# A change to a kernel

A Trainium2 kernel in raw Bass. Each change is traced through the code before it is run; then its result is given, and at the end why.

## The inputs

From the reference program:

~~~python
kernel_name = 'mk_macaron_d1_jaxref_r8_b83ca2'
~~~

The reference program's inputs, by name, type and shape:

~~~text
L0_attn_x: float32 [2, 1024, 256]
L0_attn_wq: float32 [256, 16, 128]
L0_attn_wk: float32 [256, 16, 128]
L0_attn_wv: float32 [256, 16, 128]
L0_attn_wo: float32 [16, 128, 256]
L0_ffn_gate_w: float32 [8, 256]
L0_ffn_w_up: float32 [704, 256]
L0_ffn_w_gate: float32 [704, 256]
L0_ffn_w_down: float32 [256, 704]
L0_ffn_up_A: float32 [8, 16, 256]
L0_ffn_up_B: float32 [8, 704, 16]
L0_ffn_gate_A: float32 [8, 16, 256]
L0_ffn_gate_B: float32 [8, 704, 16]
L0_ffn_down_A: float32 [8, 16, 704]
L0_ffn_down_B: float32 [8, 256, 16]
~~~

## The kernel

This version passes the check below. Parts that the changes do not touch are left out, as marked.

~~~python
from contextlib import ExitStack
import numpy as np
import concourse.bass as bass
from concourse import mybir
ALU = mybir.AluOpType
ACT = mybir.ActivationFunctionType
AX = mybir.AxisListType
F32 = mybir.dt.float32
F32R = mybir.dt.float32r
BF16 = mybir.dt.bfloat16
U32 = mybir.dt.uint32
I32 = mybir.dt.int32
ds = bass.ds
P = 128
BATCH, SEQ, D = 2, 1024, 256
TOKENS = BATCH * SEQ
TILES = TOKENS // P
SEQ_TILES = SEQ // P
KT = D // P
CHUNK = 512
CHUNKS = TOKENS // CHUNK
CT = CHUNK // P
HEADS, HD = 16, 128
PAIRS = HEADS // 2
EXPERTS, RANK, HIDDEN = 8, 16, 704
ER = EXPERTS * RANK
FULL = HIDDEN // P
TAIL = HIDDEN - FULL * P
# ... lines 29 to 34 left out
BASE_TILES = 2 * FULL + 1
LORA_TILES = 2 * FULL + 2
OFF_A = 0
OFF_ROUTE = OFF_A + KT * 2 * ER
OFF_BASE = OFF_ROUTE + KT * EXPERTS
OFF_LORA = OFF_BASE + KT * BASE_TILES * P
OFF_DOWN_A = OFF_LORA + LORA_TILES * P
# ... lines 42 to 65 stand in the diff
RAW_OF = {"k": 0, "q": 1, "v": 2, "o": 2}
def tile_groups(i):
    first = 1 - i % 2
# ... lines 69 to 74 left out
def build(nc, x_in, ffn_w, expand_w, attn_w, rope_w, out):
    with ExitStack() as ctx:
        def sem(name):
            return ctx.enter_context(nc.semaphore(name))
        def sbuf(stack, name, shape, dt=F32):
            return stack.enter_context(nc.sbuf_tensor(name, shape, dt))
        x_sb = sbuf(ctx, "x_sb", [P, TILES, D])
        xnT_h = sbuf(ctx, "xnT_h", [P, KT, TOKENS], F32R)
        xnT_l = sbuf(ctx, "xnT_l", [P, KT, TOKENS], F32R)
        ident = sbuf(ctx, "ident", [P, P])
        causal = sbuf(ctx, "causal", [P, SEQ], BF16)
        stats = sbuf(ctx, "stats", [P, 2, CT, 6])
        mean_var = sbuf(ctx, "mean_var", [P, 2, CT, 2])
# ... lines 88 to 107 stand in the diff
            base_gate = sbuf(st, "base_gate", [P, 2, CHUNK])
            up_act = sbuf(st, "up_act", [P, 2, CHUNK])
            hid = sbuf(st, "hid", [P, 2, CHUNK])
            hid_h = sbuf(st, "hid_h", [P, 2, 2, CHUNK], F32R)
# ... lines 112 to 117 left out
            top8 = sbuf(st, "top8", [P, TILES, 8])
            top_at = sbuf(st, "top_at", [P, TILES, 8], U32)
            top_f = sbuf(st, "top_f", [P, TILES, 2])
            expert_i = sbuf(st, "expert_i", [P, EXPERTS], I32)
            expert_f = sbuf(st, "expert_f", [P, EXPERTS])
            part = sbuf(st, "part", [P, 3, 2 * BATCH])
            whole = sbuf(st, "whole", [P, 2, 2 * BATCH])
            route = sbuf(st, "route", [P, TILES, 2])
# ... lines 126 to 137 stand in the diff
            v_l = sbuf(st, "v_l", [P, BATCH, SEQ_TILES, 256], F32R)
# ... lines 139 to 147 stand in the diff
            row_sum = sbuf(st, "row_sum", [P, 4])
            inv_sum = sbuf(st, "inv_sum", [P, 4])
        x_loaded = [sem(f"x_loaded{c}") for c in range(CHUNKS)]
        consts_made = sem("consts_made")
        w_loaded = [sem(f"w_loaded{i}") for i in range(PIECES)]
        expand_loaded = sem("expand_loaded")
# ... lines 154 to 160 stand in the diff
        ln_rstd = sem("ln_rstd")
        xn_ready = sem("xn_ready")
        xn_turned = sem("xn_turned")
        xn_high = sem("xn_high")
        xnT_ready = sem("xnT_ready")
        logitsT_done = sem("logitsT_done")
        logitsT_kept = sem("logitsT_kept")
        logits_ready = sem("logits_ready")
        route_chain = sem("route_chain")
# ... lines 170 to 182 left out
        base_done = sem("base_done")
# ... lines 184 to 206 left out
        wa_ready = {k: sem(f"w{k}_ready") for k in KINDS}
# ... lines 208 to 214 left out
        proj_ready = sem("proj_ready")
        v_done = sem("v_done")
        v_high = sem("v_high")
        v_ready = sem("v_ready")
        scores_done = sem("scores_done")
        max_done = sem("max_done")
        exp_done = sem("exp_done")
# ... lines 222 to 225 left out
        pT_ready = sem("pT_ready")
# ... lines 227 to 230 left out
        y_added = sem("y_added")
        stored = sem("stored")
        def need(eng, semaphore, count):
            if not isinstance(count, int) or count > 0:
                eng.wait_ge(semaphore, count)
        def low(eng, dst, src, high):
            return eng.tensor_tensor(dst, src, high.bitcast(F32), ALU.subtract)
        def logitsT(c):
            return (base_up, base_gate)[c // 2][0:EXPERTS, c % 2, :]
        def rope_low_part(eng, index, u, k):
            eng.wait_ge(proj_high, index + 1)
# ... lines 242 to 247 stand in the diff
            return ds(CHUNK * c, CHUNK)
        def w_a(w, kt, gate):
            at = OFF_A + kt * 2 * ER + gate * ER
            return w[:, at:at + ER]
        def w_route(w, kt):
            at = OFF_ROUTE + kt * EXPERTS
            return w[:, at:at + P]
        def w_base(w, kt, tile):
            at = OFF_BASE + (kt * BASE_TILES + tile) * P
            return w[:, at:at + P]
        def w_lora(w, tile):
            at = OFF_LORA + tile * P
            return w[:, at:at + P]
        def w_down_a(w, m):
            at = OFF_DOWN_A + m * ER
            return w[:, at:at + ER]
        def w_down(w, m):
            at = OFF_DOWN + m * D
# ... lines 266 to 322 left out
        def _(sp):
            def load_ffn():
                for n in range(PIECES):
                    at = slice(n * PIECE, (n + 1) * PIECE)
# ... lines 327 to 337 left out
            for c in range(CHUNKS):
                sp.dma_start(chunk_tiles(c), x_view[c]).then_inc(x_loaded[c], 16)
            load_ffn()
            sp.wait_ge(base_done, BASE_TILES * CHUNKS)
            load(0, "k")
            load(0, "q")
            sp.dma_start(rope[:], rope_w).then_inc(rope_loaded, 16)
            sp.wait_ge(lora_done, 2 * LORA_TILES * CHUNKS - 2 * CHUNKS)
            load(0, "v")
            sp.wait_ge(wa_ready["v"], 1)
# ... lines 348 to 354 stand in the diff
                sp.dma_start(out_view[c], chunk_tiles(c)).then_inc(stored, 16)
            sp.wait_ge(stored, 16 * CHUNKS)
        @block.gpsimd
        def _(pool):
            pool.memset(ident[:], 0.0).then_inc(consts_made, 1)
            pool.memset(causal[:], 0.0).then_inc(consts_made, 1)
            pool.memset(minus_half[:], -0.5).then_inc(consts_made, 1)
# ... lines 362 to 367 left out
            def layer_norm(n, k=0):
                pool.wait_ge(ln_var, n + 1)
                pool.tensor_tensor(rstd[:, k], var_eps[:, k], minus_half[:], ALU.pow).then_inc(ln_rstd, 1)
            def split_ffn(f, n):
                pool.wait_ge(w_high, SPLITS * f + n + 1)
# ... lines 373 to 382 stand in the diff
                for s in range(2):
                    pool.wait_ge(um_high, 4 * g + 3 + s)
                    if s == 0:
                        need(pool, lora_done, 22 * g)
                    low(pool, um_l[:, 2 + s], (up_act, hid)[s][:, 1], um_h[:, 2 + s])\
                        .then_inc(um_ready2, 1)
                for m in range(HT):
                    rows = P if m < FULL else TAIL
                    for j in range(2 if m < FULL else 1):
# ... lines 392 to 394 left out
                        if m == 0 and j == 0 and f == 0 and not first:
                            layer_norm(c + 3)
                    if m < FULL:
# ... lines 398 to 411 stand in the diff
            def rope_sin(index, ch):
                pool.wait_ge(proj_swapped, index + 1)
                need(pool, proj_rot, index)
                pool.tensor_tensor(rot_sin[:], swapped[:], rope[:, 1, 512 * ch:512 * ch + 512], ALU.mult)\
                    .then_inc(proj_sin, 1)
            def attention(p, first, last):
                for t in range(STEPS + (DRAIN_STEPS if last else 0)):
                    q, s = tile_at(p, t - 1)
                    if s < STEPS and not (first and t == 0):
                        n = P * (s % SEQ_TILES + 1)
                        pool.wait_ge(inv_done, STEPS * q + s + 1)
# ... lines 423 to 425 left out
                    side = side_work(p, t, first, last)
                    if side and side[0] == "proj":
                        rope_sin(side[2], side[3] // 2)
# ... lines 429 to 434 stand in the diff
                rope_sin(k, k // 2)
                if k == 0:
                    layer_norm(2 * CHUNKS - 1)
# ... lines 438 to 447 left out
        def _(act):
            def split_ffn(f, n):
                act.wait_ge(w_loaded[n // 2], 16 * (f + 1))
                at = slice(n * SPLIT, (n + 1) * SPLIT)
                act.activation(w_h[:, at], w_in[:, at], ACT.Copy).then_inc(w_high, 1)
# ... lines 453 to 462 stand in the diff
                act.activation(maskT_h[:], ps[:, BU, :], ACT.Copy).then_inc(mask_high, 1)
                for e in range(EX_C2 + 1):
                    act.wait_ge(spread_done, 6 * g + e + 1)
                    act.activation(spread[:, e], ps[:, SPREAD_BANKS[e], :], ACT.Copy).then_inc(spread_kept, 1)
                    for s in ((), (), (), (0,), (1,), (2, 3))[e]:
                        act.wait_ge(um_raw, 4 * g + s + 1)
                        act.activation(um_h[:, s], (up_act, hid)[s % 2][:, s // 2], ACT.Copy).then_inc(um_high, 1)
                for m in range(HT):
                    rows = P if m < FULL else TAIL
                    act.wait_ge(base_done, 11 * g + (2 * m + 1 if m > 0 else 2))
# ... lines 473 to 476 left out
                    act.activation(base_up[0:rows, m % 2], ps[0:rows, BU, :], ACT.Copy).then_inc(base_up_kept, 1)
                    for j in range(2):
                        act.wait_ge(up_summed, 12 * g + 2 * m + j + 1)
                        act.activation(up_act[0:rows, j], up_act[0:rows, j], ACT.Silu).then_inc(up_act_done, 1)
# ... lines 481 to 483 left out
                        act.activation(hid_h[0:rows, m % 2, j], hid[0:rows, j], ACT.Copy).then_inc(hid_high, 1)
                    act.wait_ge(mixed_done, 6 * g + m + 1)
                    act.activation(mixed_h[0:rows, m % 2], mixed[0:rows], ACT.Copy).then_inc(mixed_high, 1)
# ... lines 487 to 505 stand in the diff
            def split_pair(kind, p):
                act.wait_ge(wa_loaded[kind], 16 * (p + 1))
# ... lines 508 to 529 left out
            def attention(p, first, last):
                for t in range(STEPS + (DRAIN_STEPS if last else 0)):
                    tile = tile_of_step(p, t, T_LAG + 1, first)
                    if tile:
# ... lines 534 to 536 left out
                        for n, (slot, count) in enumerate(tile_groups(i)):
                            act.wait_ge(turned, groups_before(q, s) + n + 1)
                            bank = T_BANK + (GROUPS_AT[i] + n) % 2
# ... lines 540 to 546 left out
                    if chunk:
                        u, c, index, _, _ = chunk
                        dst = oA_h[:, 256 * c:256 * c + 256] if u % 2 == 0 else oB_h[:, c % 2]
# ... lines 550 to 554 left out
                    if t < STEPS:
                        view, a, n = score_view(t % 2, t % SEQ_TILES)
                        act.wait_ge(max_done, STEPS * p + t + 1)
                        if not (first and t < 4):
                            act.wait_ge(turned, groups_through(*tile_at(p, t - 4)))
                        act.activation(probs[t % 4][:, 0:a * n].rearrange("p (a n) -> p a n", a=a), view, ACT.Exp,
                                       bias=neg_max[:, t % 4:t % 4 + 1], scale=-1.0,
                                       accum_out=row_sum[:, t % 4:t % 4 + 1]).then_inc(exp_done, 1)
# ... lines 563 to 566 left out
                    if t == 17 and not last:
                        split_pair("v", p + 1)
                    if t == 21 and not last:
# ... lines 570 to 576 stand in the diff
            swap_halves(0, 0)
            for k in range(4):
# ... lines 579 to 588 left out
            attention(PAIRS - 1, False, True)
            ffn(1)
        @block.vector
# ... lines 592 to 599 stand in the diff
                    ins = dve.bn_aggr(mean_var[:, k, tt, :], stats[:, k, tt, :])
# ... lines 601 to 620 stand in the diff
                    dve.wait_ge(route_chain, steps[0])
# ... lines 622 to 637 stand in the diff
                for b in range(BATCH):
                    ins = dve.tensor_reduce(part[:, 0, 2 * b:2 * b + 2],
                                            top8[:, of_batch(b), 0:2].rearrange("p t j -> p j t"), AX.X, ALU.max)
# ... lines 641 to 667 left out
            def update_x(g, c, f):
                for k in range(2):
                    dve.wait_ge(out_done, 2 * g + (k + 1))
                    tiles = x_sb[:, ds(CT * c + 2 * k, 2), :].rearrange("p a d -> p (a d)")
                    dve.scalar_tensor_tensor(out=tiles, in0=ps[:, OUT0 + k, :], scalar=0.5, in1=tiles,
                                             op0=ALU.mult, op1=ALU.add).then_inc(x_updated, 1)
            def ffn_chunk(g, c, f, first):
# ... lines 675 to 688 left out
                for m in range(HT):
# ... lines 690 to 727 left out
                    if m == FULL:
                        dve.wait_ge(hid_high, 12 * g + 12)
                        low(dve, hid_l[0:rows, m % 2, 1], hid[0:rows, 1], hid_h[0:rows, m % 2, 1]).then_inc(tail_ready, 1)
                        dve.wait_ge(mixed_high, 6 * g + 6)
                        low(dve, mixed_l[0:rows, m % 2], mixed[0:rows], mixed_h[0:rows, m % 2]).then_inc(tail_ready, 1)
# ... lines 733 to 739 left out
                dve.tensor_tensor(base_gate[:, 0], base_gate[:, 0], base_gate[:, 1], ALU.add).then_inc(dm_raw, 1)
# ... lines 741 to 765 stand in the diff
                    ffn_chunk(c + 4 * f, c, f, False)
                update_x(4 * f + 3, CHUNKS - 1, f)
            def split_pair(kind, p):
                dve.wait_ge(wa_high[kind], p + 1)
                low(dve, wa_l[kind][:].rearrange("p a b -> p (a b)"), w_raw[RAW_OF[kind]][:],
                    wa_h[kind][:].rearrange("p a b -> p (a b)")).then_inc(wa_ready[kind], 1)
# ... lines 772 to 776 left out
            def rope_sum(index, k):
                dve.wait_ge(proj_cos, index + 1)
                dve.wait_ge(proj_sin, index + 1)
                dve.tensor_tensor(rot[:, k % 2], rot[:, k % 2], rot_sin[:], ALU.add).then_inc(proj_rot, 1)
# ... lines 781 to 784 left out
            def invert_sum(p, t, first):
                tile = tile_of_step(p, t, 1, first)
                if tile:
# ... lines 788 to 793 stand in the diff
                    if y:
                        b, c, index, _ = y
                        tiles = x_sb[:, SEQ_TILES * b + 2 * c:SEQ_TILES * b + 2 * c + 2, :].rearrange("p a d -> p (a d)")
                        dve.wait_ge(y_done, index + 1)
                        need(dve, y_added, index - 3)
                        dve.tensor_tensor(tiles, ps[:, MISC_BANK, :], tiles, ALU.add).then_inc(y_added, 1)
# ... lines 800 to 813 left out
                    if tile:
# ... lines 815 to 817 left out
                        for n, (slot, count) in enumerate(tile_groups(i)):
                            dve.wait_ge(pT_high, groups_before(q, s) + n + 1)
                            bank = T_BANK + (GROUPS_AT[i] + n) % 2
# ... lines 821 to 829 left out
                    if chunk:
# ... lines 831 to 834 left out
                        low(dve, l, ps[:, PV_BANK, 0:256], h).then_inc(o_ready, 1)
# ... lines 836 to 839 left out
                    if t == 17 and not last:
                        split_pair("v", p + 1)
                    if t == 21 and not last:
# ... lines 843 to 848 stand in the diff
            dve.wait_ge(rope_loaded, 16)
            rope_cos(0, 0, 0)
            dve.wait_ge(x_updated, 2 * CHUNKS)
# ... lines 852 to 858 stand in the diff
            split_pair("v", 0)
# ... lines 860 to 872 left out
        def _(pe):
            def product(dst, w, x, start, stop, skip=False):
                pe.matmul(dst, w[0], x[0], start=start, stop=False, skip_group_check=skip)
                pe.matmul(dst, w[0], x[1], start=False, stop=False, skip_group_check=skip)
# ... lines 877 to 891 stand in the diff
                for kt in range(KT):
                    product(ps[:, LOGIT_BANKS[c], :], (w_route(w_h, kt), w_route(w_l, kt)), xnT(kt, chunk_cols(c)), kt == 0, False)
# ... lines 894 to 905 stand in the diff
                pe.wait_ge(dm_ready, g + 1)
                for tt in range(CT):
                    cols = slice(P * tt, P * tt + P)
                    ins = product(ps[:, OUT0 + tt // 2, D * (tt % 2):D * (tt % 2) + D], (dm_h[:, cols], dm_l[:, cols]),
# ... lines 910 to 926 stand in the diff
                need(pe, base_gate_kept, 12 * g)
# ... lines 928 to 939 stand in the diff
                    if e >= 3:
                        pe.wait_ge(spread_kept, 6 * g + e - 2)
                    pe.matmul(ps[:, bank, :], expand[:, e], maskT_h[:], start=True, stop=False)
                    pe.matmul(ps[:, bank, :], expand[:, e], maskT_l[:], start=False, stop=True).then_inc(spread_done, 1)
# ... lines 944 to 971 left out
                for m in range(HT):
# ... lines 973 to 976 left out
                    if m < FULL:
# ... lines 978 to 985 left out
                        for j in range(2):
                            if m == 0:
# ... lines 988 to 993 stand in the diff
                            if m > 0 or j > 0:
                                pe.wait_ge(gate_summed, 12 * g + 2 * m + j)
                            lora(L1, FULL + m, 2 * j + 1).then_inc(lora_done, 1)
# ... lines 997 to 1000 left out
                    else:
                        base(BU, 2 * FULL)
                        down(m - 2)
                        for j in range(2):
                            pe.wait_ge((up_summed, gate_summed)[j], 12 * g + 2 * m)
                            lora(L0 + j, 2 * FULL, 2 * j, True, False)
                            lora(L0 + j, 2 * FULL + 1, 2 * j + 1, False, True).then_inc(lora_done, 1)
# ... lines 1008 to 1011 left out
                down(HT - 1)
# ... lines 1013 to 1027 stand in the diff
                    ffn_chunk(c + 4 * f, c, f, False)
                down_b(4 * f + 3)
            bank_user = [None]
            def misc_bank_free():
                if bank_user[0]:
                    kind, index = bank_user[0]
                    pe.wait_ge({"proj": proj_swapped, "v": v_ready, "o": y_added}[kind], index + 1)
                else:
                    pe.wait_ge(xnT_ready, KT * 2 * CHUNKS)
            def project(index, u, k, bank=MISC_BANK):
                kind = "kq"[k % 2]
                h, l = wa_h[kind], wa_l[kind]
                head, b, at = u % 2, u // 2, 512 * (k // 2)
                cols = slice(SEQ * b + at, SEQ * b + at + 512)
# ... lines 1042 to 1099 left out
            def weigh(u, c, index, q, s, first_unit):
# ... lines 1101 to 1110 left out
                for slot in range(slots):
                    kt = 2 * c + 1 - slot
# ... lines 1113 to 1116 left out
            def project_out(b, c, index, q):
# ... lines 1118 to 1121 left out
                for half in range(2):
                    at = slice(256 * c + P * half, 256 * c + P * half + P)
# ... lines 1124 to 1130 left out
            def attention(p, first, last):
                bank_user[0] = None if first else ("v", 8 * p + 3)
                for t in range(STEPS + (DRAIN_STEPS if last else 0)):
# ... lines 1134 to 1140 left out
                    if y:
                        project_out(*y)
# ... lines 1143 to 1154 stand in the diff
            attention(PAIRS - 1, False, True)
            ffn(1)
def pack_ffn(gate_w, w_up, w_gate, w_down, up_A, up_B, gate_A, gate_B, down_A, down_B):
# ... lines 1158 to 1165 left out
    up, gate = w_up.T, w_gate.T
    base = np.concatenate([up[:, :cut], gate[:, :cut], up[:, cut:], gate[:, cut:]], axis=1)
# ... lines 1168 to 1219 left out
~~~

## The check

Each version is built for the chip and then run in the instruction-level simulator with its race detector on. The run must end, and the outputs must be finite and agree with the reference within bounds. A version can fail by a data race, a semaphore race, a deadlock, NaN or inf, wrong values, a read of memory that it has not written, or a refusal by the build. The simulator fills memory that was never written with NaN and refuses most reads of bytes that still belong to an earlier tile.

## Change 1, to the kernel above

~~~diff
--- before.py
+++ after.py
@@ -42,24 +42,31 @@
 OFF_DOWN = OFF_DOWN_A + HT * ER
 OFF_DOWN_B = OFF_DOWN + HT * D
 FFN_COLS = OFF_DOWN_B + D
-DVE_SPLITS = 4
+EARLY_SPLITS = 6
 PIECES = 5
 PIECE = FFN_COLS // PIECES
 SPLITS = 2 * PIECES
 SPLIT = FFN_COLS // SPLITS
 assert SPLIT * SPLITS == FFN_COLS
 MASK_ROWS = 4 * EXPERTS
+ROUTE_CHAIN, ROUTE_MAX, ROUTE_SHIFTED, ROUTE_SUMMED = 12, 6, 7, 8
 EX_M1, EX_CM1, EX_M2, EX_CM2, EX_C1, EX_C2 = range(6)
 EX_COLS = 6 * P
 BU, BG, L0, L1, D1, D2, OUT0, OUT1 = range(8)
 SPREAD_BANKS = [BU, D1, D2, BU, D1, D2]
+LN_BANKS = [(BU, BG), (L0, L1), (D1, D2), (OUT0, OUT1)]
 LOGIT_BANKS = [BU, BG, D2, BU]
+TURNED_BANKS = [D1, D1, D1, OUT0]
 T_BANK, PV_BANK, MISC_BANK = 4, 6, 7
 UNITS = 4
 STEPS = UNITS * SEQ_TILES
 T_LAG, PV_LAG, OUT_LAG = 2, 5, 8
 ROPE_LAG = 2
 DRAIN_STEPS = OUT_LAG + 1
+EARLY_NORMS = 3
+STATS_AT, STATS_STEP = [-11, -6, 6], [1, 1, 0]
+NORM_AT, TURN_AT = [-1, 2, 7], [2, 3, 8]
+SPLIT_AT, DRAIN_SPLITS = 3, 5
 GROUPS_AT = [0, 1, 2, 3, 4, 6, 8, 10]
 UNIT_GROUPS = 12
 KINDS = ["v", "k", "q", "o"]
@@ -88,20 +95,21 @@
         var_eps = sbuf(ctx, "var_eps", [P, 2, CT])
         rstd = sbuf(ctx, "rstd", [P, 2, CT])
         minus_half = sbuf(ctx, "minus_half", [P, CT])
+        table_scratch = sbuf(ctx, "table_scratch", [P, 1])
         ps = ctx.enter_context(nc.psum_tensor("ps", [P, 8, 512], F32))
         with ExitStack() as st:
             w_in = sbuf(st, "w_in", [P, FFN_COLS])
         with ExitStack() as st:
             w_l = sbuf(st, "w_l", [P, FFN_COLS], F32R)
             expand_raw = sbuf(st, "expand_raw", [P, EX_COLS])
+            xn = sbuf(st, "xn", [P, CT, D])
+            spread = sbuf(st, "spread", [P, 6, CHUNK])
             w_h = sbuf(st, "w_h", [P, FFN_COLS], F32R)
             expand = sbuf(st, "expand", [P, 6, P], F32R)
-            xn = sbuf(st, "xn", [P, CT, D])
             cm = sbuf(st, "cm", [P, TILES, MASK_ROWS])
             cm_pad = sbuf(st, "cm_pad", [P, CT, P])
             maskT_h = sbuf(st, "maskT_h", [P, CHUNK], F32R)
             maskT_l = sbuf(st, "maskT_l", [P, CHUNK], F32R)
-            spread = sbuf(st, "spread", [P, 6, CHUNK])
             um_h = sbuf(st, "um_h", [P, 4, CHUNK], F32R)
             um_l = sbuf(st, "um_l", [P, 4, CHUNK], F32R)
             base_up = sbuf(st, "base_up", [P, 2, CHUNK])
@@ -126,12 +134,17 @@
         with ExitStack() as st:
             rope = sbuf(st, "rope", [P, 2, SEQ])
             w_raw = [sbuf(st, f"w_raw{i}", [P, 512]) for i in range(3)]
-            wa_h = {k: sbuf(st, f"w{k}_h", [P, 2, 256], F32R) for k in KINDS}
-            wa_l = {k: sbuf(st, f"w{k}_l", [P, 2, 256], F32R) for k in KINDS}
+            wa_h = {k: sbuf(st, f"w{k}_h", [P, 2, 256], F32R) for k in "vkq"}
+            wa_l = {k: sbuf(st, f"w{k}_l", [P, 2, 256], F32R) for k in "vkq"}
+            swapped = sbuf(st, "swapped", [P, 512])
+            rot = sbuf(st, "rot", [P, 2, 512])
+            rot_sin = sbuf(st, "rot_sin", [P, 512])
             qT_h = sbuf(st, "qT_h", [P, 2, SEQ], F32R)
             qT_l = sbuf(st, "qT_l", [P, 2, SEQ], F32R)
             kT_h = sbuf(st, "kT_h", [P, 2, SEQ], F32R)
             kT_l = sbuf(st, "kT_l", [P, 2, SEQ], F32R)
+            wa_h["o"] = sbuf(st, "wo_h", [P, 2, 256], F32R)
+            wa_l["o"] = sbuf(st, "wo_l", [P, 2, 256], F32R)
             oA_h = sbuf(st, "oA_h", [P, SEQ], F32R)
             oA_l = sbuf(st, "oA_l", [P, SEQ], F32R)
             v_h = sbuf(st, "v_h", [P, BATCH, SEQ_TILES, 256], F32R)
@@ -139,9 +152,6 @@
             pT_h = [sbuf(st, f"pT_h{i}", [P, 6 + 2 * i, 256], F32R) for i in range(2)]
             pT_l = [sbuf(st, f"pT_l{i}", [P, 6 + 2 * i, 256], F32R) for i in range(2)]
             probs = [sbuf(st, f"probs{i}", [P, P * (SEQ_TILES - 3 + i)]) for i in range(4)]
-            swapped = sbuf(st, "swapped", [P, 512])
-            rot = sbuf(st, "rot", [P, 2, 512])
-            rot_sin = sbuf(st, "rot_sin", [P, 512])
             oB_h = sbuf(st, "oB_h", [P, 2, 256], F32R)
             oB_l = sbuf(st, "oB_l", [P, 2, 256], F32R)
             neg_max = sbuf(st, "neg_max", [P, 4])
@@ -154,7 +164,6 @@
         expand_ready = sem("expand_ready")
         w_high = sem("w_high")
         w_ready = sem("w_ready")
-        w_ready_dve = sem("w_ready_dve")
         ln_stats = sem("ln_stats")
         ln_aggr = sem("ln_aggr")
         ln_var = sem("ln_var")
@@ -242,6 +251,9 @@
             h, l = ((kT_h, kT_l), (qT_h, qT_l))[k % 2]
             cols = slice(512 * (k // 2), 512 * (k // 2) + 512)
             low(eng, l[:, u % 2, cols], rot[:, k % 2], h[:, u % 2, cols]).then_inc(proj_ready, 1)
+        def xn_of(c):
+            return spread[:, 0:2].rearrange("p a (b d) -> p (a b) d", d=D) if c % 2 else xn
+        xn_last = probs[3][:].rearrange("p (a d) -> p a d", a=CT)
         def chunk_tiles(c):
             return x_sb[:, ds(CT * c, CT), :]
         def chunk_cols(c):
@@ -348,7 +360,9 @@
             load(0, "o")
             with sp.Fori(1, PAIRS) as p:
                 load_pair(p)
-            sp.wait_ge(y_added, 8 * PAIRS)
+            sp.wait_ge(proj_ready, UNITS * 4 * PAIRS)
+            sp.wait_ge(v_done, 2 * 4 * PAIRS)
+            sp.wait_ge(wa_ready["o"], PAIRS)
             load_ffn()
             with sp.Fori(0, CHUNKS) as c:
                 sp.wait_ge(x_updated, 2 * c + (2 * CHUNKS + 2))
@@ -373,10 +387,10 @@
                 at = slice(n * SPLIT, (n + 1) * SPLIT)
                 low(pool, w_l[:, at], w_in[:, at], w_h[:, at]).then_inc(w_ready, 1)
             def router(f):
-                pool.wait_ge(route_chain, 10 * f + 4)
+                pool.wait_ge(route_chain, ROUTE_CHAIN * f + ROUTE_MAX)
                 pool.partition_all_reduce(whole[:, 0, :], part[:, 0, :], P, bass.bass_isa.ReduceOp.max)\
                     .then_inc(route_whole, 1)
-                pool.wait_ge(route_chain, 10 * f + 6)
+                pool.wait_ge(route_chain, ROUTE_CHAIN * f + ROUTE_SUMMED)
                 pool.partition_all_reduce(whole[:, 1, :], part[:, 1, :], P, bass.bass_isa.ReduceOp.add)\
                     .then_inc(route_whole, 1)
             def ffn_chunk(g, c, f, first):
@@ -398,14 +412,20 @@
                         pool.wait_ge(mixed_high, 6 * g + m + 1)
                         low(pool, mixed_l[:, m % 2], mixed[:], mixed_h[:, m % 2]).then_inc(mixed_ready, 1)
             def ffn(f):
-                if f == 1:
+                if f == 0:
+                    for c in range(CHUNKS):
+                        layer_norm(c, c % 2)
+                        if c == CHUNKS - 2:
+                            split_ffn(f, 0)
+                else:
+                    layer_norm(2 * CHUNKS + EARLY_NORMS, EARLY_NORMS % 2)
                     pool.wait_ge(y_added, 8 * PAIRS)
                 pool.iota(expert_i[:], pattern=[[1, EXPERTS]], base=0, channel_multiplier=0).then_inc(route_whole, 1)
-                for c in range(CHUNKS):
-                    layer_norm(8 * f + c, c % 2)
-                    for n in ((), (0, 1), (2, 3), range(4, SPLITS - DVE_SPLITS))[c]:
-                        split_ffn(f, n)
+                for n in range(1 if f == 0 else DRAIN_SPLITS, EARLY_SPLITS):
+                    split_ffn(f, n)
                 router(f)
+                for n in range(EARLY_SPLITS, SPLITS):
+                    split_ffn(f, n)
                 ffn_chunk(4 * f, 0, f, True)
                 with pool.Fori(1, CHUNKS) as c:
                     ffn_chunk(c + 4 * f, c, f, False)
@@ -429,6 +449,12 @@
                     turn = rotation_to_end(p, t, first, last)
                     if turn:
                         rope_low_part(pool, turn[2], turn[1], turn[3])
+                    if last:
+                        for c in range(EARLY_NORMS):
+                            if t == STEPS + STATS_AT[c] + CT * STATS_STEP[c] + 1:
+                                layer_norm(2 * CHUNKS + c, c % 2)
+                        if 0 <= t - STEPS - SPLIT_AT - 1 < DRAIN_SPLITS:
+                            split_ffn(1, t - STEPS - SPLIT_AT - 1)
             ffn(0)
             pool.wait_ge(rope_loaded, 16)
             for k in range(4):
@@ -453,10 +479,10 @@
             def keep_logits(f, c):
                 act.wait_ge(logitsT_done, 4 * f + c + 1)
                 act.activation(logitsT(c), ps[0:EXPERTS, LOGIT_BANKS[c], :], ACT.Copy).then_inc(logitsT_kept, 1)
-            def layer_norm_high(n, c):
+            def layer_norm_high(n, c, banks=(OUT0, OUT1)):
                 for kt in range(KT):
                     act.wait_ge(xn_turned, KT * n + (kt + 1))
-                    act.activation(xnT_h[:, kt, chunk_cols(c)], ps[:, OUT0 + kt, :], ACT.Copy)\
+                    act.activation(xnT_h[:, kt, chunk_cols(c)], ps[:, banks[kt], :], ACT.Copy)\
                         .then_inc(xn_high, 1)
             def ffn_chunk(g, c, f, first):
                 act.wait_ge(mask_turned, g + 1)
@@ -487,19 +513,29 @@
                 act.wait_ge(dm_raw, g + 1)
                 act.activation(dm_h[:], base_gate[:, 0], ACT.Copy).then_inc(dm_high, 1)
             def ffn(f):
-                for c in range(CHUNKS):
-                    layer_norm_high(8 * f + c, c)
-                    for n in range(2 * c, 2 * c + 2):
+                if f == 0:
+                    for c in range(CHUNKS):
+                        layer_norm_high(c, c, LN_BANKS[c])
+                        for n in range(2 * c, 2 * c + 2):
+                            split_ffn(f, n)
+                        if c > 0:
+                            keep_logits(f, c - 1)
+                else:
+                    layer_norm_high(2 * CHUNKS + EARLY_NORMS - 1, EARLY_NORMS - 1, LN_BANKS[EARLY_NORMS - 1])
+                    act.wait_ge(y_added, 8 * PAIRS)
+                    for c in range(EARLY_NORMS):
+                        keep_logits(f, c)
+                    for n in range(DRAIN_SPLITS, EARLY_SPLITS):
                         split_ffn(f, n)
-                    if c > 0:
-                        keep_logits(f, c - 1)
-                for n in range(2 * CHUNKS, SPLITS):
+                    layer_norm_high(2 * CHUNKS + EARLY_NORMS, EARLY_NORMS, LN_BANKS[EARLY_NORMS])
+                keep_logits(f, CHUNKS - 1)
+                for n in range(2 * CHUNKS if f == 0 else EARLY_SPLITS, SPLITS):
                     split_ffn(f, n)
-                keep_logits(f, CHUNKS - 1)
                 act.wait_ge(expand_loaded, 16 * (f + 1))
                 act.activation(expand[:].rearrange("p a b -> p (a b)"), expand_raw[:], ACT.Copy).then_inc(expand_ready, 1)
-                act.wait_ge(route_chain, 10 * f + 5)
+                act.wait_ge(route_chain, ROUTE_CHAIN * f + ROUTE_SHIFTED)
                 act.activation(route[:], route[:], ACT.Exp).then_inc(route_exp, 1)
+                act.activation(table_scratch[:], minus_half[:, 0:1], ACT.Silu)
                 ffn_chunk(4 * f, 0, f, True)
                 with act.Fori(1, CHUNKS) as c:
                     ffn_chunk(c + 4 * f, c, f, False)
@@ -570,7 +606,16 @@
                         split_pair("k", p + 1)
                     if t == 23 and not last:
                         split_pair("q", p + 1)
+                    if last:
+                        for c in range(EARLY_NORMS):
+                            if t == STEPS + TURN_AT[c] + 1:
+                                layer_norm_high(2 * CHUNKS + c, c, LN_BANKS[c])
+                        if 0 <= t - STEPS - SPLIT_AT < DRAIN_SPLITS:
+                            if t == STEPS + SPLIT_AT:
+                                act.wait_ge(scores_done, STEPS * PAIRS)
+                            split_ffn(1, t - STEPS - SPLIT_AT)
             ffn(0)
+            act.activation(table_scratch[:], minus_half[:, 0:1], ACT.Exp)
             act.wait_ge(out_done, 2 * CHUNKS)
             for kind in "kq":
                 split_pair(kind, 0)
@@ -592,8 +637,13 @@
         def _(dve):
             def layer_norm_stats(n, c, k=0):
                 for tt in range(CT):
-                    ins = dve.bn_stats(stats[:, k, tt, :], x_sb[:, ds(CT * c + tt, 1), :].rearrange("p a d -> p (a d)"))
-                ins.then_inc(ln_stats, 1)
+                    tile_stats(c, tt, k, tt == CT - 1)
+                aggregate(n, k)
+            def tile_stats(c, tt, k, is_last):
+                ins = dve.bn_stats(stats[:, k, tt, :], x_sb[:, ds(CT * c + tt, 1), :].rearrange("p a d -> p (a d)"))
+                if is_last:
+                    ins.then_inc(ln_stats, 1)
+            def aggregate(n, k):
                 dve.wait_ge(ln_stats, n + 1)
                 dve.nop(nofuse=True)
                 for tt in range(CT):
@@ -601,20 +651,20 @@
                 ins.then_inc(ln_aggr, 1)
                 dve.wait_ge(ln_aggr, n + 1)
                 dve.tensor_scalar(var_eps[:, k], mean_var[:, k, :, 1], EPS, None, ALU.add).then_inc(ln_var, 1)
-            def layer_norm(n, c, k=0):
+            def layer_norm(n, c, k=0, dst=xn, ahead=0):
                 dve.wait_ge(ln_rstd, n + 1)
-                need(dve, xn_turned, KT * n)
+                need(dve, xn_turned, KT * (n - ahead))
                 for tt in range(CT):
-                    ins = dve.tensor_scalar(xn[:, tt, :], x_sb[:, ds(CT * c + tt, 1), :].rearrange("p a d -> p (a d)"),
+                    ins = dve.tensor_scalar(dst[:, tt, :], x_sb[:, ds(CT * c + tt, 1), :].rearrange("p a d -> p (a d)"),
                                             mean_var[:, k, tt, 0:1], rstd[:, k, tt:tt + 1], ALU.subtract, ALU.mult)
                 ins.then_inc(xn_ready, 1)
-            def layer_norm_low(n, c):
+            def layer_norm_low(n, c, banks=(OUT0, OUT1)):
                 for kt in range(KT):
                     dve.wait_ge(xn_high, KT * n + (kt + 1))
-                    low(dve, xnT_l[:, kt, chunk_cols(c)], ps[:, OUT0 + kt, :], xnT_h[:, kt, chunk_cols(c)])\
+                    low(dve, xnT_l[:, kt, chunk_cols(c)], ps[:, banks[kt], :], xnT_h[:, kt, chunk_cols(c)])\
                         .then_inc(xnT_ready, 1)
             def router(f):
-                steps = [10 * f]
+                steps = [ROUTE_CHAIN * f]
                 def link(ins):
                     steps[0] += 1
                     ins.then_inc(route_chain, 1)
@@ -622,16 +672,17 @@
                 def of_batch(b):
                     return slice(b * SEQ_TILES, (b + 1) * SEQ_TILES)
                 def logits(tile):
-                    return ps[:, D1, EXPERTS * tile:EXPERTS * tile + EXPERTS]
+                    return ps[:, TURNED_BANKS[tile // CT], EXPERTS * tile:EXPERTS * tile + EXPERTS]
                 def spread_over(v, b):
                     return v[:, None, 2 * b:2 * b + 2].to_broadcast([P, SEQ_TILES, 2])
-                dve.wait_ge(logits_ready, f + 1)
-                for tile in range(TILES):
-                    ins = dve.max(top8[:, tile, :], logits(tile))
-                link(ins)
-                for tile in range(TILES):
-                    ins = dve.max_index(top_at[:, tile, :], top8[:, tile, :], logits(tile))
-                link(ins)
+                for n, tiles in enumerate((range(TILES - CT), range(TILES - CT, TILES))):
+                    dve.wait_ge(logits_ready, 2 * f + n + 1)
+                    for tile in tiles:
+                        ins = dve.max(top8[:, tile, :], logits(tile))
+                    link(ins)
+                    for tile in tiles:
+                        ins = dve.max_index(top_at[:, tile, :], top8[:, tile, :], logits(tile))
+                    link(ins)
                 dve.wait_ge(route_whole, 3 * f + 1)
                 dve.tensor_copy(expert_f[:], expert_i[:])
                 link(dve.tensor_copy(top_f[:], top_at[:, :, 0:2]))
@@ -741,25 +792,27 @@
                 dve.wait_ge(dm_high, g + 1)
                 low(dve, dm_l[:], base_gate[:, 0], dm_h[:]).then_inc(dm_ready, 1)
             def ffn(f):
-                if f == 1:
-                    dve.wait_ge(y_added, 8 * PAIRS)
-                dve.memset(cm_pad[:], 0.0)
-                for c in range(CHUNKS + 1):
-                    if c < CHUNKS:
-                        if f == 0:
+                if f == 0:
+                    dve.memset(cm_pad[:], 0.0)
+                    for c in range(CHUNKS + 1):
+                        if c < CHUNKS:
                             dve.wait_ge(x_loaded[c], 16)
                             if c == 0:
                                 dve.wait_ge(consts_made, 5)
-                        layer_norm_stats(8 * f + c, c, c % 2)
-                    if c > 1:
-                        layer_norm_low(8 * f + c - 2, c - 2)
-                    if c > 0:
-                        layer_norm(8 * f + c - 1, c - 1, (c - 1) % 2)
-                layer_norm_low(8 * f + CHUNKS - 1, CHUNKS - 1)
-                for n in range(SPLITS - DVE_SPLITS, SPLITS):
-                    dve.wait_ge(w_high, SPLITS * f + n + 1)
-                    at = slice(n * SPLIT, (n + 1) * SPLIT)
-                    low(dve, w_l[:, at], w_in[:, at], w_h[:, at]).then_inc(w_ready_dve, 1)
+                            layer_norm_stats(c, c, c % 2)
+                        if c > 0:
+                            layer_norm(c - 1, c - 1, (c - 1) % 2, xn_of(c - 1), min(c - 1, 1))
+                        if c > 1:
+                            layer_norm_low(c - 2, c - 2, LN_BANKS[c - 2])
+                else:
+                    dve.wait_ge(y_added, 8 * PAIRS)
+                    dve.nop(nofuse=True)
+                    last = 2 * CHUNKS + EARLY_NORMS
+                    layer_norm_stats(last, EARLY_NORMS, EARLY_NORMS % 2)
+                    dve.memset(cm_pad[:], 0.0)
+                    layer_norm_low(last - 1, EARLY_NORMS - 1, LN_BANKS[EARLY_NORMS - 1])
+                    layer_norm(last, EARLY_NORMS, EARLY_NORMS % 2, xn_of(EARLY_NORMS), 1)
+                layer_norm_low(8 * f + CHUNKS - 1, CHUNKS - 1, LN_BANKS[CHUNKS - 1])
                 router(f)
                 ffn_chunk(4 * f, 0, f, True)
                 with dve.Fori(1, CHUNKS) as c:
@@ -788,6 +841,25 @@
                     q, s = tile
                     dve.wait_ge(exp_done, STEPS * q + s + 1)
                     dve.reciprocal(inv_sum[:, s % 4:s % 4 + 1], row_sum[:, s % 4:s % 4 + 1]).then_inc(inv_done, 1)
+            def norm_early(n, c, d):
+                k = c % 2
+                if d == STATS_AT[c]:
+                    dve.wait_ge(y_added, 8 * PAIRS - (6, 4, 2)[c])
+                    dve.nop(nofuse=True)
+                for tt in range(CT):
+                    if d == STATS_AT[c] + tt * STATS_STEP[c]:
+                        tile_stats(c, tt, k, tt == CT - 1)
+                if d == STATS_AT[c] + CT * STATS_STEP[c]:
+                    aggregate(n, k)
+                if d == NORM_AT[c]:
+                    if c == 0:
+                        dve.wait_ge(proj_ready, UNITS * 4 * PAIRS)
+                        dve.wait_ge(scores_done, STEPS * PAIRS - SEQ_TILES)
+                    elif c == 1:
+                        dve.wait_ge(scores_done, STEPS * PAIRS)
+                    layer_norm(n, c, k, xn_of(c), min(c, 1))
+                if d == TURN_AT[c] + 1:
+                    layer_norm_low(n, c, LN_BANKS[c])
             def attention(p, first, last):
                 for t in range(STEPS + (DRAIN_STEPS if last else 0)):
                     y = out_of_step(p, t, OUT_LAG + 1, first)
@@ -843,6 +915,9 @@
                         split_pair("k", p + 1)
                     if t == 23 and not last:
                         split_pair("q", p + 1)
+                    if last:
+                        for c in range(EARLY_NORMS):
+                            norm_early(2 * CHUNKS + c, c, t - STEPS)
             ffn(0)
             for kind in "kq":
                 split_pair(kind, 0)
@@ -852,7 +927,7 @@
             layer_norm_stats(2 * CHUNKS - 1, CHUNKS - 1)
             rope_cos(1, 1, 1)
             rope_sum(0, 0)
-            layer_norm(2 * CHUNKS - 1, CHUNKS - 1)
+            layer_norm(2 * CHUNKS - 1, CHUNKS - 1, dst=xn_last)
             rope_low_part(dve, 0, 0, 0)
             rope_cos(2, 2, 2)
             rope_sum(1, 1)
@@ -877,15 +952,16 @@
                 return pe.matmul(dst, w[1], x[0], start=False, stop=stop, skip_group_check=skip)
             def xnT(kt, cols):
                 return xnT_h[:, kt, cols], xnT_l[:, kt, cols]
-            def layer_norm(n):
+            def layer_norm(n, src=xn, banks=(OUT0, OUT1)):
                 pe.wait_ge(xn_ready, n + 1)
                 for kt in range(KT):
-                    need(pe, xnT_ready, KT * n - (KT - 1) + kt)
+                    if banks == (OUT0, OUT1):
+                        need(pe, xnT_ready, KT * n - (KT - 1) + kt)
                     for tt in range(CT):
-                        ins = pe.transpose(ps[:, OUT0 + kt, P * tt:P * tt + P], xn[:, tt, P * kt:P * kt + P], ident[:])
+                        ins = pe.transpose(ps[:, banks[kt], P * tt:P * tt + P], src[:, tt, P * kt:P * kt + P], ident[:])
                     ins.then_inc(xn_turned, 1)
             def router_logits(f, c):
-                pe.wait_ge(w_ready, (SPLITS - DVE_SPLITS) * f + 1)
+                pe.wait_ge(w_ready, SPLITS * f + 1)
                 pe.wait_ge(xnT_ready, KT * (8 * f + c + 1))
                 if c == 3:
                     pe.wait_ge(logitsT_kept, 4 * f + 1)
@@ -894,12 +970,12 @@
                     ins = pe.matmul(ps[:, LOGIT_BANKS[c], :], w_route(w_l, kt), xnT_l[:, kt, chunk_cols(c)], start=False,
                                     stop=(kt == KT - 1))
                 ins.then_inc(logitsT_done, 1)
-            def router(f):
-                for c in range(CHUNKS):
+            def turn_logits(f, chunks):
+                for c in chunks:
                     pe.wait_ge(logitsT_kept, 4 * f + c + 1)
                     for tt in range(CT):
                         at = EXPERTS * (CT * c + tt)
-                        ins = pe.transpose(ps[:, D1, at:at + EXPERTS], logitsT(c)[:, P * tt:P * tt + P],
+                        ins = pe.transpose(ps[:, TURNED_BANKS[c], at:at + EXPERTS], logitsT(c)[:, P * tt:P * tt + P],
                                            ident[0:EXPERTS, 0:EXPERTS])
                 ins.then_inc(logits_ready, 1)
             def down_b(g):
@@ -910,17 +986,24 @@
                                   (w_down_b(w_h), w_down_b(w_l)), False, True, skip=True)
                     if tt % 2 == 1:
                         ins.then_inc(out_done, 1)
-            def low_rank_products(g, c):
+            def low_rank_products(g, c, gates=(0, 1)):
                 need(pe, up_summed, 12 * g)
                 need(pe, gate_summed, 12 * g)
-                for gate in range(2):
+                for gate in gates:
                     for kt in range(KT):
                         ins = product(ps[:, L0 + gate, :], (w_a(w_h, kt, gate), w_a(w_l, kt, gate)),
                                       xnT(kt, chunk_cols(c)), kt == 0, kt == KT - 1)
                     ins.then_inc(low_rank, 1)
             def ffn_chunk(g, c, f, first):
                 cols = chunk_cols(c)
-                if not first:
+                def base(bank, tile):
+                    for kt in range(KT):
+                        ins = product(ps[:, bank, :], (w_base(w_h, kt, tile), w_base(w_l, kt, tile)), xnT(kt, cols),
+                                      kt == 0, kt == KT - 1)
+                    ins.then_inc(base_done, 1)
+                if first:
+                    base(BG, FULL)
+                else:
                     low_rank_products(g, c)
                 pe.wait_ge(cm_padded, g + 1)
                 need(pe, base_up_kept, 6 * g)
@@ -928,12 +1011,8 @@
                 for tt in range(CT):
                     ins = pe.transpose(ps[:, BU, P * tt:P * tt + P], cm_pad[:, tt, :], ident[:])
                 ins.then_inc(mask_turned, 1)
-                def base(bank, tile):
-                    for kt in range(KT):
-                        ins = product(ps[:, bank, :], (w_base(w_h, kt, tile), w_base(w_l, kt, tile)), xnT(kt, cols),
-                                      kt == 0, kt == KT - 1)
-                    ins.then_inc(base_done, 1)
-                base(BG, FULL)
+                if not first:
+                    base(BG, FULL)
                 pe.wait_ge(mask_ready, g + 1)
                 for e in range(EX_C2 + 1):
                     bank = SPREAD_BANKS[e]
@@ -988,6 +1067,8 @@
                                 pe.wait_ge((um_ready1, um_ready2)[j], 2 * g + 2)
                                 if j == 0:
                                     pe.wait_ge(um_raw, 4 * g + 4)
+                            if first and m == 1 and j == 0:
+                                pe.wait_ge(w_ready, SPLITS * (f + 1))
                             if m > 0 or j > 0:
                                 pe.wait_ge(up_summed, 12 * g + 2 * m + j)
                             lora(L0, m, 2 * j).then_inc(lora_done, 1)
@@ -1013,15 +1094,22 @@
             def ffn(f):
                 if f == 0:
                     pe.wait_ge(consts_made, 5)
-                for c in range(CHUNKS):
-                    layer_norm(8 * f + c)
-                    if c > 0:
-                        router_logits(f, c - 1)
+                if f == 0:
+                    for c in range(CHUNKS):
+                        layer_norm(c, xn_of(c), LN_BANKS[c])
+                        if c > 0:
+                            router_logits(f, c - 1)
+                else:
+                    for c in range(EARLY_NORMS):
+                        router_logits(f, c)
+                    pe.wait_ge(y_added, 8 * PAIRS)
+                    layer_norm(2 * CHUNKS + EARLY_NORMS, xn_of(EARLY_NORMS), LN_BANKS[EARLY_NORMS])
+                turn_logits(f, range(CHUNKS - 1))
                 router_logits(f, CHUNKS - 1)
-                low_rank_products(4 * f, 0)
-                router(f)
-                pe.wait_ge(w_ready, (SPLITS - DVE_SPLITS) * (f + 1))
-                pe.wait_ge(w_ready_dve, DVE_SPLITS * (f + 1))
+                low_rank_products(4 * f, 0, (0,))
+                turn_logits(f, range(CHUNKS - 1, CHUNKS))
+                low_rank_products(4 * f, 0, (1,))
+                pe.wait_ge(w_ready, SPLITS * f + EARLY_SPLITS)
                 pe.wait_ge(expand_ready, f + 1)
                 ffn_chunk(4 * f, 0, f, True)
                 with pe.Fori(1, CHUNKS) as c:
@@ -1143,12 +1231,19 @@
                     tile = tile_of_step(p, t, T_LAG, first)
                     if tile:
                         turn(*tile)
+                    for c in range(EARLY_NORMS if last else 0):
+                        if t == STEPS + TURN_AT[c]:
+                            if c == 0:
+                                pe.wait_ge(exp_done, STEPS * PAIRS)
+                            if c == 2:
+                                pe.wait_ge(pT_ready, UNITS * UNIT_GROUPS * PAIRS)
+                            layer_norm(2 * CHUNKS + c, xn_of(c), LN_BANKS[c])
             ffn(0)
             for k in range(4):
                 if k < 2:
                     pe.wait_ge(wa_ready["kq"[k]], 1)
                 project(k, 0, k, k)
-            layer_norm(2 * CHUNKS - 1)
+            layer_norm(2 * CHUNKS - 1, xn_last)
             attention(0, True, False)
             with pe.Fori(1, PAIRS - 1) as p:
                 attention(p, False, False)
~~~

### Trace

1. The hunks in order.
 - Constants: `EARLY_SPLITS`, `ROUTE_*`, `LN_BANKS`, `TURNED_BANKS`, and the drain schedule.
 - SBUF: `table_scratch` is new. `xn` and `spread` move before `w_h`; `swapped`, `rot` and `rot_sin` move low; `wo_*` moves after `kT_l`. `w_ready_dve` is removed, and `xn_of` and `xn_last` are added.
 - SP: the second `load_ffn` starts earlier.
 - Pool: router counts, all ten splits, early norms.
 - ACT: bank arguments, early norms and splits, dummy Silu and Exp.
 - DVE: split stats, two-part router, `norm_early`, `dst`/`ahead`.
 - PE: banks, `turn_logits`, early BG product, later wait for all weights, early norms.

2. Layout in bytes from the overlay base. `FFN_COLS` = 7440, `SPLIT` = 744. `w_in` and `w_l` cover 0..29760, `expand_raw` ..32832, `xn` ..36928, `spread` ..49216, `w_h` ..78976. On the attention side: rope ..8192, `w_raw` ..14336, v/k/q weights ..26624, `swapped` ..28672, `rot` ..32768, `rot_sin` ..34816, `qT_h` ..43008, `qT_l` ..51200, `kT_h` ..59392, `kT_l` ..67584, wo ..71680, oA ..79872. Lasting growth is one 4-byte column, so no space sum is needed.

3. Can the early DMA overwrite live bytes? It covers 0..32832: rope, raw weights, v/k/q weights, `swapped`, `rot`, and 64 bytes of `rot_sin`. `proj_ready` at 4*4*8 = 128 means every rotation has ended with its low part. `v_done` at 64 means PE has finished with wv. `wa_ready["o"]` at 8 means DVE has read the last raw o. wo itself lies at 67584 and above, untouched. Each reader is covered by a wait.

4. Can the early `xn` write hit live q? `xn` spans 32832..36928: `rot_sin`, then slot 0 of `qT_h` (34816..38912). At t=31 DVE waits `proj_ready` 128 and `scores_done` 256-8 = 248, so unit 2, the last user of slot 0, is scored. `xn_of(1)` spans 36928..41024 and reaches slot 1; before it comes `scores_done` 256. Reuse: n=10 waits `xn_turned` 18, freeing `xn`; n=11 waits 20, freeing `spread`. For f=0, n=1 needs no turn because its buffer differs, n=2 waits 2, n=3 waits 4. This closes.

5. `xn_last` is `probs[3]`, 1024 columns, seen as 4 by 256. It is written after `x_updated` 8, so the first FFN's products are finished. PE transposes it before `attention(0, ...)`, and ACT's first exp into it at t=3 follows `max_done`, which follows later PE scores. The order holds through semaphores.

6. Are x tiles final when the early stats read them? Unit 1 chunks end at t=9,11,13,15, and the lag of 9 puts y adds at t=18,20,22,24. Chunk 0 stats at t=21 wait 58, reached at t=20. Chunk 1 at t=26 waits 60, reached at t=24. Batch 1 adds fall at t=34,36,38,40; chunk 2 at t=38 waits 62, reached at t=36. Chunk 3 waits 64 in `ffn(1)`. None waits on a later DVE instruction.

7. Norm handshakes. DVE aggregates at t=25, 30, 38. Pool runs `pow` at t=26, 31, 39. DVE normalizes at t=31, 34, 39. PE turns at t=34, 35, 40. ACT high and DVE low run at t=35, 36, and for n=10 inside `ffn(1)`. `mean_var` slot 0 is rewritten at t=38, after the norm at t=31; slot 1 in `ffn(1)`, after t=34. Pool splits 0..4 at t=36..40 follow ACT's at t=35..39. Every edge points back in step number, or forward within one step without a return edge, so no cycle appears.

8. PSUM in the drain. Banks 0..3 are the score banks; PE waits `exp_done` 256 before n=8, which covers n=9. Banks 4 and 5 are the turn banks; PE waits `pT_ready` 384 before n=10. Banks 6 and 7 are taken for n=11 only after `y_added` 64. As the Trainium skill's PSUM page says, two engines on one bank and quadrant must be kept apart; these waits cover both ACT and DVE readers.

9. Early `w_h`: five splits cover 49216..64096, that is part of `qT_l`, `kT_h` and part of `kT_l`. `act.wait_ge(scores_done, STEPS * PAIRS)` stands before split 0. Split 5 and beyond follow `y_added` 64. Pool's in-place low writes follow `w_high`.

10. Split counts: Pool f=0 does 0, 1..5, 6..9; f=1 does 0..4, 5, 6..9. ACT does ten each time also. PE waits 10f+1 for route and A columns, which end at 648, below 744. It waits 10f+6 before `ffn_chunk`, giving 4464 columns. Base columns end at 3344; the m=0 lora tiles 0 and 5 end at 4112. The full wait 10(f+1) stands at m=1, j=0. The printed `down(m - 2)` cannot start before m=2. Lines 978 to 985 are left out; nothing printed shows a later weight read sooner.

11. Router: the chain gains one max and one index link, so 10→12, 4→6, 5→7, 6→8 agree. `logits_ready` rises twice per FFN and DVE waits 2f+1, then 2f+2. PE writes BU and L0 while DVE reads D1, then L1 while DVE reads OUT0. OUT0 gets chunk 3's turned logits only after `router_logits(3)` waited all `xnT_ready`. D1 at f=1 is turned after `xnT_ready` 22. `router_logits(1, 0)` waits 18 before BU.

12. Does the moved `base(BG, FULL)` clobber logits? `turn_logits` waited for every `logitsT_kept`, and precedes it on PE, so BG and `base_gate` are both consumed. At g=4 the old BG copies ended in `ffn(0)`. The `base_done` sequence is unchanged.

13. Startup deadlock question: PE `router_logits(0, 0)` needs Pool split 0, placed after Pool norm 2. That needs DVE stats(2), behind only `layer_norm(0)`. ACT split 0 comes after high(0). PE n=3 needs `xnT_ready` 5 and 6 from DVE low(2), which follows `layer_norm(3)` needing only `xn_turned` 4. No loop forms.

14. Dummy activations: `minus_half` is written by Pool long before, and ACT is behind it through `xn_turned`, itself behind `consts_made`. `table_scratch` has no reader, and both functions are finite at -0.5. `cm_pad`'s memset at f=1 lies over `v_h` and follows `y_added` 64.

15. The riskiest new access is the early `xn`/`spread` write over q. It is closed by `proj_ready` 128 with `scores_done` 248, then 256. The early weight copy is closed by `scores_done` 256. No fault remains in the printed lines; the forecast is a pass, with some doubt left for the omitted lines.

Verdict before the run: it passes the check (chance of passing: 85 in 100).

### Result

The version passed the check.

## Why change 1 passed

A near version failed with a data race:

~~~text
PsumBankConflict: PSUM bank conflict (core 0): PE WRITE(ps) and the earlier DVE READ(ps) both use PSUM bank 4, partitions 0-31, and nothing orders them: the earlier instruction is DVE instruction #85 and engine PE is only synchronized with DVE instructions through #61.
Prior Instruction I-3290 : DVE MaxIndex out=[dt.uint32@top_at_set+88:[[128, 128], [1, 8]]] in=[dt.float32@top8_set+88:[[128, 128], [1, 8]], dt.float32@ps_set+2136:[[4096, 128], [1, 8]]]  update:S[route_chain]++1
[cut]
~~~

From that version to this one:

~~~diff
--- before.py
+++ after.py
@@ -57,4 +57,5 @@
 LN_BANKS = [(BU, BG), (L0, L1), (D1, D2), (OUT0, OUT1)]
 LOGIT_BANKS = [BU, BG, D2, BU]
+TURNED_BANKS = [D1, D1, D1, OUT0]
 T_BANK, PV_BANK, MISC_BANK = 4, 6, 7
 UNITS = 4
@@ -253,4 +254,5 @@
         def xn_of(c):
             return spread[:, 0:2].rearrange("p a (b d) -> p (a b) d", d=D) if c % 2 else xn
+        xn_last = probs[3][:].rearrange("p (a d) -> p a d", a=CT)
         def chunk_tiles(c):
             return x_sb[:, ds(CT * c, CT), :]
@@ -671,5 +673,5 @@
                     return slice(b * SEQ_TILES, (b + 1) * SEQ_TILES)
                 def logits(tile):
-                    return ps[:, D1, EXPERTS * tile:EXPERTS * tile + EXPERTS]
+                    return ps[:, TURNED_BANKS[tile // CT], EXPERTS * tile:EXPERTS * tile + EXPERTS]
                 def spread_over(v, b):
                     return v[:, None, 2 * b:2 * b + 2].to_broadcast([P, SEQ_TILES, 2])
@@ -926,5 +928,5 @@
             rope_cos(1, 1, 1)
             rope_sum(0, 0)
-            layer_norm(2 * CHUNKS - 1, CHUNKS - 1)
+            layer_norm(2 * CHUNKS - 1, CHUNKS - 1, dst=xn_last)
             rope_low_part(dve, 0, 0, 0)
             rope_cos(2, 2, 2)
@@ -974,5 +976,5 @@
                     for tt in range(CT):
                         at = EXPERTS * (CT * c + tt)
-                        ins = pe.transpose(ps[:, D1, at:at + EXPERTS], logitsT(c)[:, P * tt:P * tt + P],
+                        ins = pe.transpose(ps[:, TURNED_BANKS[c], at:at + EXPERTS], logitsT(c)[:, P * tt:P * tt + P],
                                            ident[0:EXPERTS, 0:EXPERTS])
                 ins.then_inc(logits_ready, 1)
@@ -1242,5 +1244,5 @@
                     pe.wait_ge(wa_ready["kq"[k]], 1)
                 project(k, 0, k, k)
-            layer_norm(2 * CHUNKS - 1)
+            layer_norm(2 * CHUNKS - 1, xn_last)
             attention(0, True, False)
             with pe.Fori(1, PAIRS - 1) as p:
~~~

The easiest place to break is the split router. `turn_logits(f, range(CHUNKS - 1))` lets DVE start on tiles 0 to 11 in D1, and PE then turns chunk 3 with no wait on those DVE reads. `TURNED_BANKS = [D1, D1, D1, OUT0]` keeps the two engines on banks 4 and 6.

The near version used D1 for all chunks. Its message names bank 4 and a `MaxIndex` at `ps_set+2136`. That is 2048 + 88, and 88 / 8 = 11: the last tile of DVE's first group. `top_at_set+88` gives tile 11 too. The PE write is not named, but the counts point to a chunk 3 transpose. Leaving out waits and nops, DVE's #61 is the last `layer_norm_low` of chunk 3, which `router_logits(0, 3)` waits for, and #85 is the 24th instruction after it: twelve `max` and twelve `max_index`. The next PE write to bank 4 in the near version is the chunk 3 transpose. The other difference, `xn_last`, moves an SBUF buffer and does not bear on this message. The column ranges are disjoint, but the PSUM page makes the hazard bank × quadrant, as the message does.

OUT0 is free by then. `router_logits(f, 3)` first waits `xnT_ready` at 8 or 24, so DVE's low reads of chunk 3 are complete, and each of those waited for ACT's high read. DVE reads OUT0 only after `logits_ready` reaches 2f + 2.

Before change 1 D1 was safe for every chunk, because `logits_ready` rose once, after all the transposes.

On a chip. No chip run of this version is shown, and a pass in the simulator leaves that open.

The trace in hindsight. The forecast was right. Step 11 comes nearest to the deciding point: it names OUT0 for chunk 3 and gives OUT0's wait. It pairs the D1 reads only with writes to BU and L0, though; the chunk 3 write to OUT0 can run beside them too, and it is the different bank that makes this safe.

Step 13 is false in "needing only `xn_turned` 4": `layer_norm(3)` also waits `ln_rstd` at 4, from Pool's norm 3, which stands behind Pool split 0. It is also false in "behind only `layer_norm(0)`": stats 0 and 1, with their load waits, stand before stats(2). Split 0 needs only ACT's first split, after high(0), so there is still no loop.

Step 6's y-add times, step 8's score banks and part of step 10 rest on left-out lines. The simulator pass settles those doubts for this check only.

To carry over. When one handshake over a PSUM bank is split so that a consumer starts on the first part, check that the producer's remaining writes go to another bank or wait for those reads; disjoint columns in one bank and quadrant do not suffice.
